# A change to a kernel

A Trainium2 kernel in raw Bass. Each change is traced through the code before it is run; then its result is given, and at the end why.

## The inputs

From the reference program:

~~~python
kernel_name = 'mk_gnn_resnorm_d2_gnn_r8_c187a4'
~~~

The reference program's inputs, by name, type and shape:

~~~text
x: float32 [12500, 64]
src: int32 [200000]
dst: int32 [200000]
edge_attr_16: float32 [200000, 16]
L0_gnn_W1: float32 [144, 64]
L0_gnn_b1: float32 [64]
L0_gnn_W2: float32 [144, 64]
L0_gnn_b2: float32 [64]
L0_gnn_W3: float32 [144, 64]
L0_gnn_b3: float32 [64]
L1_gnn_W1: float32 [64, 64]
L1_gnn_b1: float32 [64]
L1_gnn_W2: float32 [64, 64]
L1_gnn_b2: float32 [64]
~~~

## The kernel

This version passes the check below. Parts that the changes do not touch are left out, as marked.

~~~python
import itertools
from contextlib import ExitStack
import concourse.bass as bass
from concourse import mybir
F32 = mybir.dt.float32
BF16 = mybir.dt.bfloat16
FP8 = mybir.dt.float8e4
FP16 = mybir.dt.float16
U8 = mybir.dt.uint8
I32 = mybir.dt.int32
ALU = mybir.AluOpType
ACT = mybir.ActivationFunctionType
# ... lines 13 to 15 left out
def bass_gnn_resnorm(nc, x, src, dst, edge_attr, W, b, out):
    N, D = x.shape
    E, ED = edge_attr.shape
    P = 128
    TILES = 8
    GROUP = TILES * P
    GROUPS = -(-E // GROUP)
    GROUPS += GROUPS % 2
    WINDOW = 128
    WINDOWS = -(-N // WINDOW)
# ... lines 26 to 29 left out
    BATCH = TURN * TURNS
    BATCHES = -(-N // BATCH)
    NODES = max(BATCHES * BATCH, N - 1 + WINDOW, WINDOWS * WINDOW)
# ... lines 33 to 38 left out
    DENSE = 20
    SCATTERED = (DENSE * BATCH * E // N - GROUP) // (2 * GROUP) * 2
    LOOSE = GROUPS - SCATTERED
    BLOCKS = -(-N // P)
    CHUNKS = 7
    CHUNK = BLOCKS // CHUNKS
# ... lines 45 to 48 left out
    assert BLOCKS == CHUNK * CHUNKS and BLOCKS * P == BATCHES * BATCH and BATCHES == 4 * CHUNKS
# ... lines 50 to 57 left out
    SPAN = 4
    BINS = BATCH // SPAN
    PER_WINDOW = 16
    WIDTH = SPAN * PER_WINDOW
    COLUMNS = BLOCKS * SPAN
    PIECE = BLOCKS * WIDTH
    RING = 6
    BUILT = DENSE * CHUNKS
    assert CHUNKS * WIDTH == BATCH and COLUMNS <= 512
    POSITIONS = DENSE * CHUNKS
# ... lines 68 to 85 left out
    for plan in (first_plan, later_plan):
        plan.group_of = {q: i for i, q in enumerate(plan.group_at)}
        assert len(plan.group_of) == LOOSE
        plan.opens = {d: min(q for q, at in enumerate(plan.chunk_at) if at and at[0] == d) for d in range(DENSE)}
        plan.closes = {d: max(q for q, at in enumerate(plan.chunk_at) if at and at[0] == d) for d in range(DENSE)}
        plan.number = [sum(1 for at in plan.chunk_at[:q] if at) for q in range(plan.span)]
    UNITS = []
    for t in range(first_plan.span):
        if t < SCATTERED:
            UNITS.append((t, t, None))
        if t in first_plan.group_of:
            UNITS.append((t, SCATTERED + first_plan.group_of[t], first_plan.group_of[t]))
    assert sorted(g for _, g, _ in UNITS) == list(range(GROUPS))
    UNIT_OF_GROUP = {g: u for u, (_, g, _) in enumerate(UNITS)}
    EDGE_UNIT_AT = {t: u for u, (t, _, i) in enumerate(UNITS) if i is None}
    LOOSE_UNIT_AT = {t: u for u, (t, _, i) in enumerate(UNITS) if i is not None}
    ADDS_AFTER = list(itertools.accumulate(1 if i is None else 3 for _, _, i in UNITS))
    def units_needed(batch):
        return [UNIT_OF_GROUP[g] for g in range(SCATTERED if batch >= DENSE else 0, need_abs(batch))]
    def first_adds(batch):
        return ADDS_AFTER[max(units_needed(batch))]
    first_plan.start, later_plan.start = {}, {}
    ready = {}
    for batch in range(BATCHES):
        sums = max(UNITS[u][0] for u in units_needed(batch)) + 1
        ready[batch] = max(sums, first_plan.closes[batch] + 1) if batch < DENSE else sums
    at = 0
    for batch in sorted(range(BATCHES), key=lambda batch: ready[batch]):
        at = max(ready[batch], at + 4)
        first_plan.start[batch] = at
    for batch in range(BATCHES):
        later_plan.start[batch] = later_plan.closes[batch] + 1 if batch < DENSE else 0
        if groups_needed(batch):
            later_plan.start[batch] = max(later_plan.start[batch],
                                          later_plan.group_at[groups_needed(batch) - 1] + 1)
    for plan in (first_plan, later_plan):
        plan.order = sorted(range(BATCHES), key=lambda batch: plan.start[batch])
# ... lines 123 to 136 stand in the diff
        def pb(name):
            return ctx.enter_context(nc.psum_tensor(name, [P, 512], F32))
        def sem(name):
            return ctx.enter_context(nc.semaphore(name))
        table_x = nc.dram_tensor("table_x", (BATCHES * BATCH, ROW), BF16).ap()
        table_a = nc.dram_tensor("table_a", (BATCHES * BATCH, ROW), BF16).ap()
        table_b = nc.dram_tensor("table_b", (BATCHES * BATCH, ROW), BF16).ap()
        matrix = nc.dram_tensor("matrix", (DENSE * P, CHUNKS * PIECE), U8).ap()
        key_dram = nc.dram_tensor("key_dram", (SCATTERED * GROUP + P,), F32)
        cut_dram = nc.dram_tensor("cut_dram", (UPPER * P,), I32).ap()
        least_dram = nc.dram_tensor("least_dram", (1, GROUPS), F32).ap()
        wide_dram = nc.dram_tensor("wide_dram", (1, GROUPS), F32).ap()
        broken_dram = nc.dram_tensor("broken_dram", (1, P), F32).ap()
        tables = [table_x, table_a, table_b, table_a, table_b]
        key_flat = key_dram.ap()
        key_rows = key_flat.rearrange("(e o) -> e o", o=1)
# ... lines 153 to 160 left out
        cut_index = sb("cut_index", [BINS, DENSE], I32)
# ... lines 162 to 165 left out
        onehot = sb("onehot", [P, 2, TILES, WINDOW], BF16)
        count_16 = sb("count_16", [P, WINDOW], BF16)
        iota_x = sb("iota_x", [P, COLUMNS], FP16)
        ident = sb("ident", [P, P])
# ... lines 170 to 181 left out
        assert CHUNK * D == 2 * BATCH
# ... lines 183 to 186 left out
        far_onehot = work[:, 0, :, :].rearrange("p k c -> p (k c)")[:, 0:TILES * WINDOW // 2].bitcast(BF16)
        far_onehot = far_onehot.rearrange("p (j w) -> p j w", j=TILES)
        count_i = onehot[:, :, :, :].rearrange("p k j w -> p (k j w)").bitcast(I32)[:, 0:COLUMNS]
# ... lines 190 to 193 left out
        ring_words = RING * (P + COLUMNS) // 2
        ring = build[:, 0:ring_words].bitcast(BF16).rearrange("p (r c) -> p r c", r=RING)
        outside, x_i, lane_i, bin_i, lane_f0, lane_f1, x_f0, x_f1 = (
            build[:, ring_words + n * BINS:ring_words + (n + 1) * BINS] for n in range(8))
        key_i = outside.bitcast(I32)
        x_i, lane_i, bin_i = (of.bitcast(I32) for of in (x_i, lane_i, bin_i))
        lane_f, x_f = (lane_f0, lane_f1), (x_f0, x_f1)
        key_tile = build[0:BINS, ring_words + 8 * BINS:ring_words + 8 * BINS + P]
        assert ring_words + 8 * BINS + P <= 6 * BATCH
# ... lines 203 to 206 left out
        by_group, at = of_words(sums_own, 0, pairs, 2 * GROUP)
        by_group_f, at = of_words(sums_own, at, pairs, 2 * GROUP)
        hot_low, at = of_words(sums_own, 0, P, hot_words)
        at = max(at, 4 * GROUP)
        dst_i, at = of_words(sums_own, at, P, GROUPS * TILES)
        dst_f, at = of_words(sums_own, at, P, GROUPS * TILES)
        line_f, at = of_words(sums_own, at, P, LINE + HALO)
        key_f, at = of_words(sums_own, at, P, LINE + NEAR_HALO)
        step_f, at = of_words(sums_own, at, P, LINE + HALO)
        hot_high, at = of_words(sums_own, at, P, SAMPLES * UPPER // 2 + 1)
        low_f, at = of_words(sums_own, at, P, SAMPLES)
        high_f, at = of_words(sums_own, at, P, SAMPLES)
        high_i, at = of_words(sums_own, at, P, SAMPLES)
        hist, at = of_words(sums_own, at, P, UPPER)
        prefix_a, at = of_words(sums_own, at, P, UPPER)
        prefix_b, at = of_words(sums_own, at, P, UPPER)
        cuts, at = of_words(sums_own, at, P, UPPER)
        cuts_i, at = of_words(sums_own, at, P, UPPER)
        verdict, at = of_words(sums_own, at, P, 12)
        bounds, at = of_words(sums_own, at, pairs, 6)
        below, at = of_words(sums_own, at, P, P)
        ones, at = of_words(sums_own, at, P, P)
        pad, at = of_words(sums_own, at, 1, P)
        assert at <= NODES
        by_group, dst_i, cuts_i, high_i = (of.bitcast(I32) for of in (by_group, dst_i, cuts_i, high_i))
# ... lines 232 to 235 left out
        line_dst, at = of_words(spare, 0, P, LINE + HALO)
        line_src, at = of_words(spare, at, P, LINE + NEAR_HALO)
        bin_line, at = of_words(spare, at, P, LINE + NEAR_HALO)
        lane_line, at = of_words(spare, at, P, LINE + NEAR_HALO)
        near_32, at = of_words(spare, at, P, GROUPS * TILES)
        least_all, at = of_words(spare, at, P, GROUPS)
        assert at <= SLOTS * PIECE // 4
        line_dst, line_src, bin_line, lane_line = (of.bitcast(I32) for of in (line_dst, line_src, bin_line, lane_line))
        near_32 = near_32.rearrange("p (g j) -> p g j", j=TILES)
        count_far, at = of_words(spare, 0, P, WINDOW)
        far, at = of_words(spare, at, P, 2 * TILES)
        far = far.rearrange("p (k j) -> p k j", k=2)
        wide_row, at = of_words(spare, at, 1, GROUPS)
        wide_row = wide_row.bitcast(I32)
        index, at = of_words(spare, at, P, 2 * TILES)
# ... lines 251 to 255 left out
        low_bank = [pb(n) for n in ("window", "side", "conv", "dense_sum")]
        pair_bank = [ctx.enter_context(nc.psum_tensor(f"pair{k}", [P, 2, 512], F32)) for k in range(2)]
        window = [low_bank[0], pair_bank[0][:, 0, :]]
        side = [low_bank[1], pair_bank[0][:, 1, :]]
        conv = [low_bank[2], pair_bank[1][:, 0, :]]
        dense_sum = [low_bank[3], pair_bank[1][:, 1, :]]
        x_banks = low_bank
        names = ("dst_in group_in line_in weights_in const const_i cleared prep least_out least_in "
                 "near_ready onehot_ready summed added group_done edge_spread edge_rest edge_split "
# ... lines 265 to 271 left out
                 "key_landed key_turned decode_step decoded bin_hot bin_done evicted").split()
        S = {n: sem(n) for n in names}
# ... lines 274 to 281 left out
        def before(layer, layers=range(LAYERS)):
            return BATCHES * sum(1 for other in layers if other < layer)
        def reach(eng, s, value):
            if not (isinstance(value, int) and value <= 0):
                eng.wait_ge(s, value)
# ... lines 287 to 294 left out
        class Way:
# ... lines 296 to 301 left out
            def adds(self, layer):
                if self.uneven:
                    return GROUPS + 2 * layer * self.many
                return ADDS_AFTER[-1] + 2 * (layer - 1) * self.many
# ... lines 306 to 315 left out
        UNEVEN, EVEN = Way(True), Way(False)
# ... lines 317 to 324 left out
        def steps_at(stages, plan, q):
            for n, batch in enumerate(plan.order):
                if q - plan.start[batch] in stages:
                    stages[q - plan.start[batch]](n, n % 2, nodes_of(batch))
        def all_pairs(eng, group, start, stop):
            def pair_of(pair):
                for k in range(2):
                    group(pair * 2 + k, k)
# ... lines 333 to 335 left out
        LOAD_SLOT = [j % 2 if j < POSITIONS else j % SLOTS for j in range(LAYERS * POSITIONS)]
        LOAD_AFTER, LOAD_COUNT = [], []
        for j, slot in enumerate(LOAD_SLOT):
            earlier = [i for i in range(max(0, j - 2 * SLOTS), j) if LOAD_SLOT[i] == slot]
            LOAD_AFTER.append(earlier[-1] if earlier else None)
            LOAD_COUNT.append(sum(1 for i in range(j + 1) if LOAD_SLOT[i] == slot))
        def stores_of(layer, batches):
            place = {batch: n for n, batch in enumerate(PLANS[layer].order)}
# ... lines 344 to 349 left out
        def table_chunk(table, c):
            return table[c * CHUNK * P:(c + 1) * CHUNK * P, :].rearrange("(b l) d -> l b d", l=P)
        block = ctx.enter_context(nc.Block())
        @block.sync
        def _(sp):
# ... lines 355 to 384 left out
            for layer in range(LAYERS):
                for half in range(2):
                    c = slice(half * D, (half + 1) * D)
                    if layer < GCN1:
# ... lines 389 to 391 left out
                        for part in range(PARTS):
                            loads.append((edge_w[PART_AT[part]:PART_AT[part] + ED, layer, c],
# ... lines 394 to 398 left out
                    for to, of in loads:
                        sp.dma_start(to, of).then_inc(S["weights_in"], 16)
# ... lines 401 to 408 left out
            sp.dma_start(cut_index[:, :], cut_dram[0:DENSE * BINS].rearrange("(d p) -> p d", p=BINS),
# ... lines 410 to 420 left out
            def both_attributes(pair):
                for k in range(2):
                    attributes(pair * 2 + k, pair * 2 + k, k)
            def sources(layer, g, k):
# ... lines 425 to 427 left out
                of = src[bass.ds(g * GROUP, held * TILES)]
                sp.dma_start(index[0:held, k, :], of.rearrange("(p j) -> p j", j=TILES)).then_inc(fetched[k], 16)
# ... lines 430 to 446 left out
            def counts_load(j):
                layer, number = divmod(j, POSITIONS)
                batch, c = [at for at in PLANS[layer].chunk_at if at][number]
                slot = LOAD_SLOT[j]
# ... lines 451 to 455 left out
                elif LOAD_AFTER[j] is None:
                    for k in range(2):
                        sp.wait_ge(window_stored[k], 16 * len(range(k, BUILT, 2)))
                rows = matrix[batch * P:(batch + 1) * P, :].rearrange("l (v s) -> l v s", v=CHUNKS)
                sp.dma_start(counts[:, slot, :].bitcast(U8).rearrange("p (v s) -> p v s", v=CHUNKS),
                             rows[:, :, c * CHUNK * WIDTH:(c + 1) * CHUNK * WIDTH]).then_inc(counts_landed[slot], 16)
            def window_store(w):
                batch, v = divmod(w, CHUNKS)
                sp.wait_ge(S["evicted"], PER_WINDOW // 2 * (w + 1))
                sp.dma_start(matrix[batch * P:(batch + 1) * P, v * PIECE:(v + 1) * PIECE],
                             counts[:, 2 + w % 2, :].bitcast(U8)).then_inc(window_stored[w % 2], 16)
            def parts_load(layer, c):
                for k, value in enumerate(stores_of(layer - 1, batches_of(c))):
                    reach(sp, stored[k], value)
                sp.dma_start(parts[:, c * CHUNK:(c + 1) * CHUNK, :], table_chunk(tables[layer], c)
                             ).then_inc(parts_landed[c], 16)
            def stores_at(layer, q):
                plan = PLANS[layer]
                for n, batch in enumerate(plan.order):
                    if q - plan.start[batch] == STORE_STEP[layer]:
                        store_of(layer)(n, n % 2, nodes_of(batch), batch == BATCHES - 1)
            def first_attributes(t):
                for of, at in ((LOOSE_UNIT_AT, t + 1), (EDGE_UNIT_AT, t + 2)):
                    if at in of:
                        u = of[at]
                        attributes(u, UNITS[u][1], u % 2)
            sp.wait_ge(S["uneven_ready"], 1)
            is_uneven = sp.value_load(uneven[0:1, 0:1], min_val=0, max_val=1)
            with sp.If(is_uneven > 0):
# ... lines 485 to 487 left out
                for layer in range(LAYERS):
                    for g in range(2):
                        sources(layer, g, g)
                    rounds(sp, lambda pair: [sources(layer, pair * 2 + k, k) for k in range(2)], 1, GROUPS // 2 - 1)
# ... lines 492 to 499 left out
            with sp.If(is_uneven < 1):
# ... lines 501 to 503 left out
                for layer in range(LAYERS):
                    plan = PLANS[layer]
                    for q in range(plan.span):
# ... lines 507 to 509 left out
                        if layer == 0:
                            first_attributes(q)
                            if q < BUILT:
                                window_store(q)
                        at = q + (2 if layer == 0 else SLOTS)
                        until = layer * POSITIONS + (plan.number[at] + 1 if at < plan.span else
# ... lines 516 to 522 left out
                        if layer < LAYERS - 1 and c in EARLY:
                            sp.wait_ge(S["counts_used"], layer * POSITIONS + plan.number[q] + 1)
# ... lines 525 to 531 left out
        def _(pool):
# ... lines 533 to 538 left out
            pool.iota(count_i[:, 0:COLUMNS], pattern=[[1, COLUMNS]], base=0, channel_multiplier=0).then_inc(S["const_i"], 1)
# ... lines 540 to 545 left out
            def gather_keys(d):
                reach(pool, S["key_turned"], d)
                pool.indirect_dma_start(
                    out=key_tile[:, :], out_offset=None, in_=key_rows,
# ... lines 550 to 568 left out
            with pool.If(is_uneven < 1):
# ... lines 570 to 577 left out
                def gather_tile(i, j):
                    if i > 1 and j == 0:
                        pool.wait_ge(S["summed"], LOOSE_UNIT_AT[first_plan.group_at[i - 2]] + 1)
# ... lines 581 to 587 left out
                for t in range(-1, first_plan.span):
                    for of, at in ((LOOSE_UNIT_AT, t), (EDGE_UNIT_AT, t + 1)):
                        if at in of:
                            split_edges(of[at])
                    if t >= 0 and t + CHUNKS in TURN_AT:
                        gather_keys(TURN_AT[t + CHUNKS])
# ... lines 594 to 605 left out
        def _(act):
            def spread_edges(spent):
                def spread(u, k):
                    landings = u // 2 if isinstance(u, int) else (u - k) // 2
                    reach(act, edge_landed[k], landings * 16 + 16)
                    reach(act, spent, u - 1)
                    act.copy(edge_f[:, k, :, 0:ED], edge_in[:, k, :].rearrange("p (j d) -> p j d", d=ED)
                             ).then_inc(S["edge_spread"], 1)
                return spread
# ... lines 615 to 682 left out
            def load_x(c):
                first, last = c * CHUNK * P, min((c + 1) * CHUNK * P, N)
# ... lines 685 to 693 left out
            for c in range(CHUNKS):
                blocks = slice(c * CHUNK, (c + 1) * CHUNK)
                act.wait_ge(x_landed[c % 4], x_loads(c))
                act.copy(parts[:, blocks, 0:D], table_in[c % 4]).then_inc(S["x_high"], 1)
                for q in range(4):
                    first, last = c * CHUNK + q * 4, min(c * CHUNK + q * 4 + 4, (c + 1) * CHUNK)
# ... lines 700 to 706 left out
                if c + 4 < CHUNKS:
                    load_x(c + 4)
            act.wait_ge(S["keys_stored"], 16)
            act.wait_ge(S["cuts_in"], 16)
            act.wait_ge(S["uneven_ready"], 1)
            act.copy(sums_own[:, :], zeros[:, :].to_broadcast((P, NODES))).then_inc(S["zeroed"], 1)
            act.wait_ge(S["const"], CONSTANTS)
            act.wait_ge(S["weights_in"], 16 * WEIGHT_LOADS)
            is_uneven = act.value_load(uneven[0:1, 0:1], min_val=0, max_val=1)
            with act.If(is_uneven > 0):
                all_pairs(act, spread_edges(S["group_done"]), 0, GROUPS // 2)
                for layer in range(LAYERS):
                    step_of = whole_phase(stages(UNEVEN, layer))
                    step_of(0)
                    rounds(act, step_of, 1, HALF)
            with act.If(is_uneven < 1):
# ... lines 723 to 735 stand in the diff
                    for k, value in enumerate(stores_of(layer - 1, batches_of(c))):
                        reach(act, stored[k], value)
                    act.dma_start(parts[:, c * CHUNK:(c + 1) * CHUNK, :], table_chunk(tables[layer], c)
                                  ).then_inc(parts_landed[c], 16)
                spread(0, 0)
                for t in range(first_plan.span):
                    steps_at(stages(EVEN, 0), first_plan, t)
# ... lines 743 to 757 stand in the diff
                    for q in range(POSITIONS):
                        if q < trail(layer - 1):
                            steps_at(stages(EVEN, layer - 1), last, last.span + q)
                            for c in LATE:
                                finished = max(last.start[n] for n in batches_of(c)) + STORE_STEP[layer - 1] + 1
                                if q == max(finished - last.span, 0):
                                    late_parts(layer, c)
                        steps_at(stages(EVEN, layer), later_plan, q)
                for q in range(trail(LAYERS - 1)):
                    steps_at(stages(EVEN, LAYERS - 1), later_plan, POSITIONS + q)
        @block.vector
        def _(dve):
            dve.memset(by_group[96:pairs, :], -1).then_inc(S["cleared"], 1)
            dve.memset(line_src[96:P, LINE:LINE + NEAR_HALO], NOWHERE).then_inc(S["cleared"], 1)
            dve.memset(dst_i[:, FULL * TILES:GROUPS * TILES], -1).then_inc(S["cleared"], 1)
            dve.memset(index_all[:, LOOSE - 1, :], 0).then_inc(S["cleared"], 1)
# ... lines 774 to 780 left out
            dve.tensor_scalar(ident[:, :], count_i[:, 0:P], 0.0, None, ALU.is_equal).then_inc(S["const"], 1)
            dve.tensor_scalar(below[:, :], count_i[:, 0:P], 0.0, None, ALU.is_gt).then_inc(S["const"], 1)
            dve.wait_ge(S["const"], 3)
            dve.tensor_scalar(center.rearrange("p (h j) -> p h j", h=2),
                              ident[D:2 * D, D:2 * D].unsqueeze(1).to_broadcast((D, 2, D)),
# ... lines 786 to 789 left out
            dve.tensor_copy(iota_x[:, :], count_i[:, 0:COLUMNS]).then_inc(S["const"], 1)
# ... lines 791 to 795 left out
            pair = "p (k e) -> p k e"
# ... lines 797 to 799 left out
            dve.tensor_reduce(bounds[:, 2:4], by_group_f.rearrange(pair, k=2), AX.X, ALU.max).then_inc(S["prep"], 1)
# ... lines 801 to 805 left out
            dve.tensor_reduce(bounds[:, 0:2], held.rearrange(pair, k=2), AX.X, ALU.min).then_inc(S["prep"], 1)
# ... lines 807 to 809 left out
            dve.tensor_scalar(bounds[:, 4:6], bounds[:, 2:4], float(WINDOW), None, ALU.is_ge).then_inc(S["prep"], 1)
# ... lines 811 to 831 left out
            then(dve.tensor_scalar(line_dst, line_dst, SPAN - 1, None, ALU.bitwise_and))
            then(dve.scalar_tensor_tensor(out=key_f, in0=line_src, scalar=float(SPAN), in1=line_dst[:, near_own],
# ... lines 834 to 840 left out
            dve.tensor_copy(hist, pair_bank[0][:, 0, 0:UPPER]).then_inc(S["hist_held"], 1)
            dve.wait_ge(S["prefix_ready"], 1)
            then(dve.memset(prefix_a[:, 0:1], 0.0))
            then(dve.tensor_copy(prefix_a[:, 1:UPPER], pair_bank[1][:, 0, 0:UPPER - 1]))
            of, to = prefix_a, prefix_b
            shift_by = 1
            while shift_by < UPPER:
                then(dve.tensor_copy(to[:, 0:shift_by], of[:, 0:shift_by]))
                then(dve.tensor_tensor(to[:, shift_by:UPPER], of[:, shift_by:UPPER], of[:, 0:UPPER - shift_by], ALU.add))
                of, to = to, of
                shift_by *= 2
            then(dve.tensor_tensor(cuts, pair_bank[1][:, 1, 0:UPPER], of, ALU.add))
# ... lines 853 to 900 left out
            for c in range(CHUNKS):
                blocks = slice(c * CHUNK, (c + 1) * CHUNK)
# ... lines 903 to 918 left out
            def spread(targets):
                return targets.unsqueeze(2).to_broadcast((P, TILES, WINDOW))
            def each(row):
                return row.unsqueeze(1).to_broadcast((P, TILES, WINDOW))
            def add_edges(bank, at, done, column=0):
                to = edge_resid[0:WIDE, bass.ds(at, WINDOW)]
                dve.tensor_tensor(to, bank[0:WIDE, column:column + WINDOW], to, ALU.add).then_inc(done, 1)
            def add_rows(bank, at, done, count_before):
                to = sums_own[0:D, bass.ds(at, WINDOW)]
                dve.tensor_tensor(to, bank[0:D, 0:WINDOW], to, ALU.add).then_inc(done, 1)
                dve.wait_ge(done, count_before + 1)
                dve.tensor_tensor(to, bank[D:2 * D, 0:WINDOW], to, ALU.add).then_inc(done, 1)
            def group_place(g):
                return dve.value_load(least_row[0:1, bass.ds(g, 1)], min_val=0, max_val=N - 1)
            def add(way, layer, g, k):
                held = g if layer is None else way.adds(layer) + g * 2
                reach(dve, S["summed"], (0 if layer is None else way.first(layer)) + g + 1)
                reach(dve, S["added"], held)
                at = group_place(g if layer is None else way.origin + g)
                if layer is None:
# ... lines 939 to 949 stand in the diff
                    add_edges(window[0], at, S["added"], WINDOW)
                    add_rows(window[0], at, S["added"], held + 1)
            def add_far(layer, g):
                per = 2 if layer is None else 3
                held = g + 1 if layer is None else UNEVEN.adds(layer) + g * 2 + 2
                first = 0 if layer is None else UNEVEN.first(layer)
                wide = dve.value_load(wide_row[0:1, bass.ds(g, 1)], min_val=0, max_val=1)
                with dve.If(wide > 0):
                    reach(dve, S["added"], held)
                    dve.tensor_scalar(far[:, 0, :], of_group(near_32, g), least_all[:, bass.ds(g, 1)], 1.0,
                                      ALU.add, ALU.add).then_inc(S["far_prep"], 1)
                    dve.tensor_scalar(far[:, 1, :], of_group(near_32, g), float(WINDOW), None,
                                      ALU.is_ge).then_inc(S["far_prep"], 1)
                    dve.tensor_scalar(count_far[:, :], count_16[:, :], 1.0, None, ALU.add).then_inc(S["far_prep"], 1)
                    dve.wait_ge(S["far_prep"], 3)
# ... lines 965 to 967 left out
                    with dve.Fori(0, WINDOWS) as w:
                        dve.wait_ge(S["far_added"], w * per + per)
                        dve.tensor_tensor(far_onehot[:, :, :], each(count_far[:, :]), spread(far[:, 0, :]),
                                          ALU.is_equal).then_inc(S["far_onehot"], 1)
                        dve.wait_ge(S["far_summed"], w + 1)
                        dve.tensor_scalar(count_far[:, :], count_far[:, :], float(WINDOW), None,
                                          ALU.add).then_inc(S["far_added"], 1)
                        if layer is None:
                            add_edges(side[0], w * WINDOW, S["far_added"])
                        else:
                            add_rows(side[0], w * WINDOW, S["far_added"], w * per + per + 1)
# ... lines 979 to 983 left out
            def hot_group(spent, u, g, k):
                reach(dve, spent, u - 1)
                dve.tensor_tensor(onehot[:, k, :, :], each(count_16[:, :]), spread(of_group(near, g)),
# ... lines 987 to 1007 left out
            def last_sums(layer):
                add(UNEVEN, layer, GROUPS - 1, 1)
                add_far(layer, GROUPS - 1)
                dve.wait_ge(S["added"], GROUPS if layer is None else UNEVEN.adds(layer + 1))
# ... lines 1012 to 1101 left out
            dve.wait_ge(S["zeroed"], 2)
            is_uneven = dve.value_load(uneven[0:1, 0:1], min_val=0, max_val=1)
            with dve.If(is_uneven > 0):
                all_pairs(dve, uneven_edges, 0, GROUPS // 2)
                last_sums(None)
                for layer in range(LAYERS):
                    if layer:
                        dve.wait_ge(S["cleared_sums"], layer * BATCHES)
                    all_pairs(dve, uneven_group(layer), 0, GROUPS // 2)
                    last_sums(layer)
                    step_of = whole_phase(stages(UNEVEN, layer))
                    step_of(0)
                    rounds(dve, step_of, 1, HALF)
            with dve.If(is_uneven < 1):
                done = [0]
                def next_step(ins):
# ... lines 1118 to 1127 stand in the diff
                    next_step(dve.tensor_scalar(bin_i, key_i, 16, None, ALU.logical_shift_right))
                    next_step(dve.tensor_copy(x_f[d % 2], x_i))
                    first = d * BINS % P
                    middle = min(BINS, P - first)
                    for begin, end, of in ((0, middle, first), (middle, BINS, first - P)):
                        if begin < end:
                            next_step(dve.scalar_tensor_tensor(
                                out=outside[:, begin:end], in0=bin_i[:, begin:end], scalar=-float(of),
                                in1=count_16[:, begin:end], op0=ALU.add, op1=ALU.not_equal))
                    next_step(dve.scalar_tensor_tensor(out=lane_f[d % 2], in0=outside, scalar=float(2 * P),
                                                       in1=lane_i, op0=ALU.mult, op1=ALU.add))
                def hot_bin(t, i):
                    d, v = divmod(t, CHUNKS)
                    b = v * PER_WINDOW + i
                    number = t * PER_WINDOW + i
                    slot = number % RING
                    reach(dve, S["bin_done"], number - RING + 1)
                    dve.tensor_scalar(ring[:, slot, 0:P], count_16[:, :], lane_f[d % 2][:, b:b + 1], None,
                                      ALU.is_equal).then_inc(S["bin_hot"], 1)
                    dve.tensor_scalar(ring[:, slot, P:P + COLUMNS], iota_x[:, :], x_f[d % 2][:, b:b + 1], None,
                                      ALU.is_equal).then_inc(S["bin_hot"], 1)
                def four_bins(t, i):
                    if t < BUILT:
                        for j in range(4):
                            hot_bin(t, 4 * i + j)
                def unit(u):
                    hot_group(S["summed"], u, UNITS[u][1], u % 2)
                def add_dense(layer, batch, added):
                    to = sums_own[0:D, nodes_of(batch)]
                    D0 = layer * DENSE + batch
                    plan = PLANS[layer]
                    reach(dve, S["counts_used"], layer * POSITIONS + plan.number[plan.closes[batch]] + 1)
                    reach(dve, S["added"], added)
                    bank = dense_sum[0 if layer == 0 else D0 % 2]
                    dve.tensor_tensor(to, bank[0:D, 0:BATCH], to, ALU.add).then_inc(S["dense_added"], 1)
                    dve.wait_ge(S["dense_added"], D0 * 2 + 1)
                    dve.tensor_tensor(to, bank[D:2 * D, 0:BATCH], to, ALU.add).then_inc(S["dense_added"], 1)
                    dve.wait_ge(S["dense_added"], D0 * 2 + 2)
                def adds_at(layer, q, added):
                    for batch in range(DENSE):
# ... lines 1168 to 1191 stand in the diff
                    for q in range(POSITIONS):
                        if q < trail(layer - 1):
                            adds_at(layer - 1, last.span + q, added)
                        if q == later_plan.group_at[0]:
                            dve.wait_ge(S["cleared_sums"], layer * BATCHES)
                        if q - 1 in later_plan.group_of:
                            i = later_plan.group_of[q - 1]
                            add(EVEN, layer, i, i % 2)
                            added = EVEN.adds(layer) + 2 * i + 2
                        if q + 1 in later_plan.group_of:
                            i = later_plan.group_of[q + 1]
                            hot_group(S["summed"], EVEN.first(layer) + i, SCATTERED + i, i % 2)
                        adds_at(layer, q, added)
                        if q < trail(layer - 1):
                            steps_at(stages(EVEN, layer - 1), last, last.span + q)
                        steps_at(stages(EVEN, layer), later_plan, q)
                for q in range(trail(LAYERS - 1)):
                    adds_at(LAYERS - 1, POSITIONS + q, added)
                    steps_at(stages(EVEN, LAYERS - 1), later_plan, POSITIONS + q)
        @block.tensor
        def _(pe):
            pe.wait_ge(S["const"], CONSTANTS)
            for c in range(CHUNKS):
                pe.wait_ge(x_landed[c % 4], x_loads(c))
                for q in range(4):
                    reach(pe, S["x_taken"], 4 * (c - 1) + q + 1)
                    blocks = range(q * 4, min(q * 4 + 4, CHUNK))
                    for i in blocks:
                        ins = pe.transpose(x_banks[q][0:D, (i - q * 4) * P:(i - q * 4 + 1) * P],
                                           table_in[c % 4][:, i, :], ident[:, :])
                    ins.then_inc(S["x_turned"], 1)
                if c == 1:
                    pe.wait_ge(S["hist_hot"], 2)
                    for i in range(SAMPLES):
                        ins = pe.matmul(pair_bank[0][:, 0, 0:UPPER], hot_low[:, i, :], hot_high[:, i, :],
# ... lines 1227 to 1229 left out
                    pe.matmul(pair_bank[1][:, 0, 0:UPPER], ones, hist, start=True, stop=True)
                    pe.matmul(pair_bank[1][:, 1, 0:UPPER], below, hist, start=True, stop=True
# ... lines 1232 to 1236 left out
            def edge_sums(bank, k, hot, column=0):
                for j in range(TILES):
                    ins = pe.matmul(bank[0:D, column:column + WINDOW], edge_bits[:, k, j * WIDE:j * WIDE + D], hot[:, j, :],
                                    start=j == 0, stop=j == TILES - 1)
                return ins
            def high_sums(bank, k, hot, rows):
                for j in range(TILES):
                    pe.matmul(bank[:, 0:WINDOW], row_parts[:, rows, j, 0:2 * D], hot[:, j, :], start=j == 0, stop=False)
            def low_sums(bank, k, hot, rows):
                for j in range(TILES):
                    column = slice((j % 2) * D, (j % 2 + 1) * D)
                    ins = pe.matmul(bank[column, 0:WINDOW], row_parts[:, rows, j, 2 * D:3 * D], hot[:, j, :],
# ... lines 1249 to 1265 left out
            def sums(layer):
                def group(g, k):
                    first = 0 if layer is None else UNEVEN.first(layer)
                    reach(pe, S["onehot_ready"], first + g + 1)
                    if layer is None:
                        reach(pe, S["added"], g - 1)
                        reach(pe, S["edge_split"], g + 1)
                    else:
                        reach(pe, S["added"], UNEVEN.adds(layer) + g * 2 - 2)
# ... lines 1275 to 1279 left out
            def stages(way, layer):
# ... lines 1281 to 1284 left out
                def gate(n):
# ... lines 1286 to 1290 left out
                    if layer == 0:
                        reach(pe, S["added"], first_adds(batch))
                    elif groups_needed(batch):
                        reach(pe, S["added"], EVEN.adds(layer) + 2 * groups_needed(batch))
                def degree(n, k, nodes):
                    if way.single(layer):
                        reach(pe, S["added"], first_adds(PLANS[0].order[n]))
# ... lines 1298 to 1332 left out
                def turn_result(n, k, nodes):
                    reach_alone(pe, S["result_ready"], base + n + 1)
                    for q in range(TURNS):
                        ins = pe.transpose(side[bank[k]][0:TURN, q * D:(q + 1) * D], h_stage[:, k, q * TURN:(q + 1) * TURN],
                                           ident[0:D, 0:D])
                    ins.then_inc(S["turned_ready"], 1)
                return {0: {0: degree, 1: convolve, 2: turn_result},
                        1: {0: degree_and_convolve, 1: turn_result},
                        LN1: {0: convolve, 1: centre, 2: variance, 4: turn_result},
                        GCN1: {0: degree_and_convolve, 2: turn_result},
                        LN2: {0: degree_and_convolve, 2: centre, 3: variance, 5: turn_result}}[layer]
            is_uneven = pe.value_load(uneven[0:1, 0:1], min_val=0, max_val=1)
            with pe.If(is_uneven > 0):
                all_pairs(pe, sums(None), 0, GROUPS // 2)
                for layer in range(LAYERS):
                    if layer:
                        pe.wait_ge(S["result_ready"], before(layer))
                        pe.wait_ge(S["part_rest"], before(layer))
                    all_pairs(pe, sums(layer), 0, GROUPS // 2)
                    pe.wait_ge(S["sums_done"], layer + 2)
                    step_of = whole_phase(stages(UNEVEN, layer))
# ... lines 1354 to 1380 stand in the diff
                    slot = LOAD_SLOT[layer * POSITIONS + PLANS[layer].number[q]]
                    first = q == PLANS[layer].opens[batch] and i == 0
                    pe.matmul(dense_of(layer, batch), parts[:, c * CHUNK + i, 0:2 * D],
                              counts_of(slot, i), start=first, stop=False)
                def dense_of(layer, batch):
                    bank = dense_sum[0 if layer == 0 else (layer * DENSE + batch) % 2]
                    return bank[:, 0:BATCH].rearrange("p (v c) -> p v c", c=WIDTH)
                def counts_of(slot, i):
                    held = counts[:, slot, :].rearrange("p (v b c) -> p v b c", v=CHUNKS, b=CHUNK)
                    return held[:, :, i, :]
                def chunk_ready(layer, q):
                    plan = PLANS[layer]
                    batch, c = plan.chunk_at[q]
                    j = layer * POSITIONS + plan.number[q]
                    D0 = layer * DENSE + batch
                    if batch == 0:
                        reach(pe, parts_landed[c], 16 * layer)
                        pe.wait_ge(S["x_low"], c + 1)
                    pe.wait_ge(counts_landed[LOAD_SLOT[j]], LOAD_COUNT[j] * 16)
                    if q == plan.opens[batch]:
                        reach(pe, S["dense_added"], 2 * (D0 if layer == 0 else max(D0 - 1, DENSE)))
                def chunk_low(layer, q):
                    plan = PLANS[layer]
                    batch, c = plan.chunk_at[q]
                    slot = LOAD_SLOT[layer * POSITIONS + plan.number[q]]
                    for i in range(CHUNK):
                        column = slice((i % 2) * D, (i % 2 + 1) * D)
                        ins = pe.matmul(dense_of(layer, batch)[column, :, :], parts[:, c * CHUNK + i, 2 * D:3 * D],
                                        counts_of(slot, i), start=False,
                                        stop=q == plan.closes[batch] and i >= CHUNK - 2)
# ... lines 1411 to 1436 stand in the diff
                            reach(pe, S["added"], ADDS_AFTER[LOOSE_UNIT_AT[first_plan.group_at[i - 1]]])
                        pe.wait_ge(landed[i % 2], (i // 2 + 1) * TILES * 16)
                        high_sums(window[0], k, onehot[:, k, :, :], i % 2)
                    if has_chunk:
                        chunk_low(0, t)
                    if loose is not None:
                        low_sums(window[0], k, onehot[:, k, :, :], i % 2)
                        edge_sums(window[0], k, onehot[:, k, :, :], WINDOW).then_inc(S["summed"], 1)
                def position(layer, q):
                    chunk_ready(layer, q)
                    for i in range(CHUNK):
                        chunk_high(layer, q, i)
                    if q in later_plan.group_of:
                        g = later_plan.group_of[q]
                        k = g % 2
                        pe.wait_ge(S["onehot_ready"], EVEN.first(layer) + g + 1)
                        reach(pe, S["added"], EVEN.adds(layer) + max(2 * g - 2, 0))
# ... lines 1454 to 1462 left out
                pe.wait_ge(S["evicted"], BUILT * PER_WINDOW // 2)
# ... lines 1464 to 1476 left out
def kernel(**inputs):
# ... lines 1478 to 1483 left out
    for name in _INS:
        a = _np.ascontiguousarray(inputs[name])
        arrays[f"in_{name}_dram"] = a
        args.append(nc.dram_tensor(f"in_{name}_dram", a.shape, _mybir.dt.from_np(a.dtype), kind="ExternalInput").ap())
# ... lines 1488 to 1491 left out
~~~

## The check

Each version is built for the chip and then run in the instruction-level simulator with its race detector on. The run must end, and the outputs must be finite and agree with the reference within bounds. A version can fail by a data race, a semaphore race, a deadlock, NaN or inf, wrong values, a read of memory that it has not written, or a refusal by the build. The simulator fills memory that was never written with NaN and refuses most reads of bytes that still belong to an earlier tile. The race detector takes semaphore waits and drains, with what follows from them, as order. Queue order serves between TensorE's matmuls and transposes, except in the row-tile case below; on another engine it does not order a compute instruction's write after an earlier compute instruction's read, whatever the distance. It also counts as data races, when nothing orders them, two engines on one PSUM bank and 32-partition quadrant, reads included; two matmuls from different row tiles of one tiling mode into one bank and quadrant; and two Pool instructions in which different Q7 cores both read or both write the same 16 partitions, the cores being counted from each operand's start partition. A wait on an engine's compute instruction covers its earlier compute instructions. Most reads of SBUF or PSUM bytes last written under another tensor's name are refused, padding included.

## Change 1, to the kernel above

~~~diff
--- before.py
+++ after.py
@@ -123,14 +123,7 @@
     PLANS = [first_plan] + [later_plan] * (LAYERS - 1)
     def trail(layer):
         return max(PLANS[layer].start.values()) + STORE_STEP[layer] + 3 - PLANS[layer].span
-    PAIRS = []
     TURN_AT = {CHUNKS * d - 3: d for d in range(1, DENSE)}
-    PAIRS.append(("keys", 0))
-    for t in range(BUILT):
-        if t in TURN_AT:
-            PAIRS.append(("keys", TURN_AT[t]))
-        PAIRS.extend(("bins", t * PER_WINDOW // 2 + i) for i in range(PER_WINDOW // 2))
-    PAIR_OF = {use: u for u, use in enumerate(PAIRS)}
     with ExitStack() as ctx:
         def sb(name, shape, dt=F32):
             return ctx.enter_context(nc.sbuf_tensor(name, shape, dt))
@@ -723,13 +716,12 @@
                 spread = spread_edges(S["summed"])
                 def evict(number):
                     w, i = divmod(number, PER_WINDOW // 2)
-                    use = PAIR_OF["bins", number]
                     to = counts[:, 2 + w % 2, :].rearrange("p (b g i c) -> p i b g c", b=BLOCKS, i=2, c=SPAN)
                     act.wait_ge(S["bin_done"], 2 * number + 2)
                     if i == 0:
                         reach(act, window_stored[w % 2], 16 * (w // 2))
                     act.copy(to[:, :, :, i, :],
-                             pair_bank[use % 2][:, :, 0:COLUMNS].rearrange("p i (b c) -> p i b c", c=SPAN),
+                             pair_bank[number % 2][:, :, 0:COLUMNS].rearrange("p i (b c) -> p i b c", c=SPAN),
                              saturate=False).then_inc(S["evicted"], 1)
                 def late_parts(layer, c):
                     act.wait_ge(S["counts_used"], layer * POSITIONS)
@@ -743,15 +735,11 @@
                     if t < BUILT:
                         for i in range(2):
                             evict(t * PER_WINDOW // 2 + i)
-                    if t in LOOSE_UNIT_AT:
-                        spread(LOOSE_UNIT_AT[t], LOOSE_UNIT_AT[t] % 2)
+                    for of, at in ((LOOSE_UNIT_AT, t), (EDGE_UNIT_AT, t + 1)):
+                        if at in of:
+                            spread(of[at], of[at] % 2)
                     if t < BUILT:
-                        for i in range(2, 5):
-                            evict(t * PER_WINDOW // 2 + i)
-                    if t + 1 in EDGE_UNIT_AT:
-                        spread(EDGE_UNIT_AT[t + 1], EDGE_UNIT_AT[t + 1] % 2)
-                    if t < BUILT:
-                        for i in range(5, 8):
+                        for i in range(2, 8):
                             evict(t * PER_WINDOW // 2 + i)
                 for layer in range(1, LAYERS):
                     last = PLANS[layer - 1]
@@ -939,11 +927,10 @@
                     add_edges(window[k], at, S["added"])
                 else:
                     add_rows(window[k], at, S["added"], held)
-            def add_unit(u):
+            def add_unit(u, at):
                 held = ADDS_AFTER[u - 1] if u else 0
                 dve.wait_ge(S["summed"], u + 1)
                 reach(dve, S["added"], held)
-                at = group_place(UNITS[u][1])
                 if UNITS[u][2] is None:
                     add_edges(window[0], at, S["added"], 2 * WINDOW)
                 else:
@@ -1118,10 +1105,11 @@
                     ins.then_inc(S["decode_step"], 1)
                     done[0] += 1
                     dve.wait_ge(S["decode_step"], done[0])
-                def decode(d):
-                    turned_keys = pair_bank[PAIR_OF["keys", d] % 2][:, 0, 0:BINS]
+                def take_keys(d):
+                    turned_keys = low_bank[0][:, 3 * WINDOW:3 * WINDOW + BINS]
                     dve.wait_ge(S["key_turned"], d + 1)
                     dve.tensor_copy(key_i, turned_keys).then_inc(S["decoded"], 1)
+                def decode(d):
                     dve.wait_ge(S["decoded"], d + 1)
                     next_step(dve.tensor_scalar(x_i, key_i, 511, None, ALU.bitwise_and))
                     next_step(dve.tensor_scalar(lane_i, key_i, 9, P - 1, ALU.logical_shift_right, ALU.bitwise_and))
@@ -1168,24 +1156,32 @@
                         if PLANS[layer].closes[batch] + 1 == q:
                             add_dense(layer, batch, added)
                 added = 0
+                places = {}
+                take_keys(0)
                 decode(0)
                 unit(0)
+                places[0] = group_place(UNITS[0][1])
                 for t in range(first_plan.span):
+                    four_bins(t, 0)
                     adds_at(0, t, added)
-                    four_bins(t, 0)
-                    if t in TURN_AT:
-                        decode(TURN_AT[t])
                     four_bins(t, 1)
                     for of, at in ((LOOSE_UNIT_AT, t - 1), (EDGE_UNIT_AT, t)):
                         if at in of:
-                            add_unit(of[at])
+                            add_unit(of[at], places.pop(of[at]))
                             added = ADDS_AFTER[of[at]]
+                    if t in TURN_AT:
+                        take_keys(TURN_AT[t])
                     if t in LOOSE_UNIT_AT:
                         unit(LOOSE_UNIT_AT[t])
                     four_bins(t, 2)
                     if t + 1 in EDGE_UNIT_AT:
                         unit(EDGE_UNIT_AT[t + 1])
+                    for of, at in ((LOOSE_UNIT_AT, t), (EDGE_UNIT_AT, t + 1)):
+                        if at in of:
+                            places[of[at]] = group_place(UNITS[of[at]][1])
                     four_bins(t, 3)
+                    if t in TURN_AT:
+                        decode(TURN_AT[t])
                     steps_at(stages(EVEN, 0), first_plan, t)
                 for layer in range(1, LAYERS):
                     last = PLANS[layer - 1]
@@ -1354,27 +1350,18 @@
                     step_of(0)
                     rounds(pe, step_of, 1, HALF)
             with pe.If(is_uneven < 1):
-                def pair_free(use):
-                    if use > 1:
-                        what, number = PAIRS[use - 2]
-                        if what == "bins":
-                            pe.wait_ge(S["evicted"], number + 1)
-                        else:
-                            pe.wait_ge(S["decoded"], number + 1)
                 def turn_keys(d):
-                    use = PAIR_OF["keys", d]
                     pe.wait_ge(S["key_landed"], 16 * (d + 1))
-                    pair_free(use)
-                    pe.transpose(pair_bank[use % 2][:, 0, 0:BINS], key_tile[:, :], ident[0:BINS, 0:BINS]
+                    pe.transpose(low_bank[0][:, 3 * WINDOW:3 * WINDOW + BINS], key_tile[:, :], ident[0:BINS, 0:BINS]
                                  ).then_inc(S["key_turned"], 1)
                 def sum_bin(t, i):
                     number = t * PER_WINDOW + i
-                    use = PAIR_OF["bins", number // 2]
+                    pair = number // 2
                     slot = number % RING
                     if number % 2 == 0:
-                        pair_free(use)
+                        reach(pe, S["evicted"], pair - 1)
                     pe.wait_ge(S["bin_hot"], 2 * number + 2)
-                    pe.matmul(pair_bank[use % 2][:, number % 2, 0:COLUMNS], ring[:, slot, 0:P],
+                    pe.matmul(pair_bank[pair % 2][:, number % 2, 0:COLUMNS], ring[:, slot, 0:P],
                               ring[:, slot, P:P + COLUMNS], start=True, stop=True).then_inc(S["bin_done"], 1)
                 def chunk_high(layer, q, i):
                     batch, c = PLANS[layer].chunk_at[q]
@@ -1411,26 +1398,28 @@
                     ins.then_inc(S["counts_used"], 1)
                 def first_position(t):
                     has_chunk = first_plan.chunk_at[t] is not None
+                    reach(pe, S["decoded"], 1 + sum(1 for at in TURN_AT if at < t))
+                    if t - 1 in EDGE_UNIT_AT:
+                        reach(pe, S["added"], ADDS_AFTER[EDGE_UNIT_AT[t - 1]])
                     if t in TURN_AT:
                         turn_keys(TURN_AT[t])
                     if t in EDGE_UNIT_AT:
                         u = EDGE_UNIT_AT[t]
                         pe.wait_ge(S["onehot_ready"], u + 1)
                         pe.wait_ge(S["edge_split"], u + 1)
-                        if t - 1 in EDGE_UNIT_AT:
-                            reach(pe, S["added"], ADDS_AFTER[EDGE_UNIT_AT[t - 1]])
                         edge_sums(window[0], u % 2, onehot[:, u % 2, :, :], 2 * WINDOW).then_inc(S["summed"], 1)
-                    if has_chunk:
-                        chunk_ready(0, t)
                     for i in range(PER_WINDOW):
                         if t < BUILT:
                             sum_bin(t, i)
-                        if has_chunk and i < CHUNK:
-                            chunk_high(0, t, i)
+                        if has_chunk and i == PER_WINDOW - CHUNK:
+                            chunk_ready(0, t)
+                        if has_chunk and i >= PER_WINDOW - CHUNK:
+                            chunk_high(0, t, i - (PER_WINDOW - CHUNK))
                     loose = LOOSE_UNIT_AT.get(t)
                     if loose is not None:
                         k = loose % 2
                         i = UNITS[loose][2]
+                        pe.wait_ge(S["decoded"], 1 + sum(1 for at in TURN_AT if at <= t))
                         pe.wait_ge(S["onehot_ready"], loose + 1)
                         pe.wait_ge(S["edge_split"], loose + 1)
                         if i:
~~~

### Trace

1. The hunks, in order.
- `PAIRS` and `PAIR_OF` go; bins alone use the two pair banks.
- `evict` reads `pair_bank[number % 2]`.
- ACT: both `spread` calls move between evictions 1 and 2 of a position.
- `add_unit` takes `at`, a register value loaded earlier.
- `decode` splits into `take_keys` (reads `low_bank[0]`, columns 384 up) and the arithmetic.
- DVE loop: `four_bins(t, 0)` goes before `adds_at`; `take_keys` follows the adds; `group_place` comes early; `decode` comes last.
- PE: `pair_free` goes; `turn_keys` writes `low_bank[0]`; `sum_bin` waits on `evicted`.
- `first_position`: waits on `decoded` and `added` at the head; `chunk_ready` and `chunk_high` start at i = 2; there is a `decoded` wait before `high_sums`.

2. Shapes. `CHUNKS * WIDTH == BATCH` gives 7*64 = 448, so BINS = 112. With BATCHES = 28, BLOCKS = 98, CHUNK = 14 and COLUMNS = 392. Bank 0 now holds rows at 0:128, loose edges at 128:256, scattered edges at 256:384 and keys at 384:496. That is within 512, and no columns overlap. `PER_WINDOW - CHUNK` = 2, so `chunk_high` gets 0 to 13. The transpose is fp32 [112,128] to [128,112], the same operand form as before.

3. Does the transpose disturb an open group in bank 0? The Trainium skill says a first matmul clears written bits for the whole bank and its quadrants, not the data. `turn_keys` comes before `edge_sums` of its position, and the groups of t-1 ended with `low_sums` and `edge_sums`. `high_sums` and `low_sums` have only `chunk_low` between them, in another bank. No group is open, and finished sums keep their data.

4. Bin banks. Pair p uses bank p%2; its former user is p-2, whose eviction makes `evicted` p-1. The line is `reach(pe, S["evicted"], pair - 1)`. Pair 0 and pair 1 wait on nothing there, but `bin_hot` brings DVE past its histogram reads. Pair 2 waits for 1, and pair 1119 for 1118. `evict` waits `bin_done` 2*number+2. ACT and PE meet no unordered pair.

5. Bank 0, keys against adds. Take t = 4 (d = 1), and suppose a loose unit at 3. PE issues `turn_keys(1)` after only `decoded` >= 1, a possible edge `added` and `key_landed`; none of these covers the loose add of 3, which DVE does in iteration 4. Is the collision open? In iteration 4, `four_bins(4, 1)` ends with hot_bin number 71, which waits `bin_done` >= 71-6+1 = 66. That is `sum_bin(4, 1)`, behind `turn_keys` and `edge_sums` on PE. A wait covers earlier instructions, so the add reads after both writes. The last key position, 130, is below BUILT = 140, so bins always exist there. The line that closes it is `reach(dve, S["bin_done"], number - RING + 1)`.

6. The other direction: bank 0 writes after these reads. `take_keys(1)` and the adds lie before `four_bins(4, 2)`, and `sum_bin(4, 8)` waits its `bin_hot`. So `high_sums` at 4 and everything at 5 follow the reads. The head's `decoded` >= 1 + keys before t and the loose wait with `at <= t` say the same again. At a position with a loose unit, its `onehot_ready` comes after the adds of that iteration. The moved `added` wait has its value from iteration t-1.

7. `take_keys(1)` against `edge_sums(4)`: `key_turned` alone would not cover it, but `bin_done` 66 does. For key 0, `first_position(0)` waits `decoded` >= 1 before it touches the bank.

8. `turn_keys(0)` is a new first use of `low_bank[0]`. That bank is `x_banks[0]`, into which PE transposed chunk 6 and from which the x blocks are taken. PE's loop waits `4 * (c - 1) + q + 1`, at most 21 for q = 0 at c = 6, so the taking of chunk 6 is not covered by that loop. Formerly the first bank 0 write was `edge_sums(0)`, covered by `onehot_ready` from DVE after `dve.wait_ge(S["zeroed"], 2)`, and ACT increments `zeroed` after its x loop. The key transpose precedes that DVE work and has `key_landed`. Whether PE waits for all of `x_taken` before this, in lines 1232 to 1236 or around the call, is not printed. This stays the one place no printed line closes.

9. `key_i` shares bytes with `outside`. `take_keys(d)` overwrites them; the previous `decode` waited `decode_step` after every instruction, its last reader included, so the write is ordered. `decode(1)` at t = 4 writes `lane_f[1]` and `x_f[1]`, used from t = 7; positions 4 to 6 use index 0. The reuse of index 1 at d = 3 (t = 18) follows position 13's `hot_bin` reads by DVE order. Is that enough for a write after a read on DVE? `hot_bin` reads at t <= 13 increment `bin_hot`, PE waits it for `bin_done`, and DVE waits that `bin_done` later. So it is ordered.

10. Register places. Iteration t stores loose t and edge t+1; iteration t+1 pops loose t and edge t+1. `places[0]` covers edge 0. Every pop has its entry, and at most a few values are live. `least_row` is not rewritten in between by any printed line.

11. Deadlock. PE at t needs `decoded` and `added` from iteration t-1. `four_bins(t, 0)` waits at most `bin_done` 16t-2, from the previous position. `chunk_ready` after `sum_bin(t, 2)` may wait `dense_added`, done in `adds_at` after `four_bins(t, 0)`; `adds_at` waits `counts_used` of t-1, already issued. `four_bins(t, 1)` needs `bin_done` 16t+2, and `sum_bin(t, 0)` and `(t, 1)` run before `chunk_ready`. `take_keys` needs the head transpose, which PE has issued. No cycle.

12. ACT's earlier `spread` of edge t+1 waits `summed` u-1. With a loose unit at t, u-2 is edge t, summed at the head of PE's position t. Its data was requested by SP at q = t-1, before `window_store(t-1)`, which needs only evictions of earlier positions. ACT is not blocked on its own later evictions.

13. Weighing. Slots, counts, bank sharing and waits agree, and the steady-state collisions close through `bin_done` and `bin_hot`. The riskiest new access is the key transpose into bank 0, closed in the loop by the RING wait of `hot_bin`. Its first use, against the take of the last x chunk, rests on unprinted PE lines; a bank conflict there would be the first failure. On the printed lines the forecast is a pass.

Verdict before the run: it passes the check (chance of passing: 69 in 100).

### Result

The version passed the check. It also gave the right result on a Trainium2 chip.

## Why change 1 passed

A near version failed with a data race:

~~~text
PsumBankConflict: PSUM bank conflict (core 0): PE WRITE(window) and the earlier DVE READ(window) both use PSUM bank 0, partitions 0-31, and nothing orders them: the earlier instruction is DVE instruction #311 and engine PE is only synchronized with DVE instructions through #310.
Prior Instruction I-20959 : DVE TensorCopy wait:S[key_turned]>=2 out=[dt.int32@work_set+1560:[[3584, 128], [1, 112]]] in=[dt.float32@window_set+384:[[512, 128], [1, 112]]]  update:S[decoded]++1
[cut]
~~~

From that version to this one (the hunks that bear on the fault; 3 others are left out):

~~~diff
--- before.py
+++ after.py
@@ -1106,8 +1106,9 @@
                     done[0] += 1
                     dve.wait_ge(S["decode_step"], done[0])
-                def decode(d):
+                def take_keys(d):
                     turned_keys = low_bank[0][:, 3 * WINDOW:3 * WINDOW + BINS]
                     dve.wait_ge(S["key_turned"], d + 1)
                     dve.tensor_copy(key_i, turned_keys).then_inc(S["decoded"], 1)
+                def decode(d):
                     dve.wait_ge(S["decoded"], d + 1)
                     next_step(dve.tensor_scalar(x_i, key_i, 511, None, ALU.bitwise_and))
@@ -1168,4 +1170,6 @@
                             add_unit(of[at], places.pop(of[at]))
                             added = ADDS_AFTER[of[at]]
+                    if t in TURN_AT:
+                        take_keys(TURN_AT[t])
                     if t in LOOSE_UNIT_AT:
                         unit(LOOSE_UNIT_AT[t])
@@ -1396,4 +1399,7 @@
                 def first_position(t):
                     has_chunk = first_plan.chunk_at[t] is not None
+                    reach(pe, S["decoded"], 1 + sum(1 for at in TURN_AT if at < t))
+                    if t - 1 in EDGE_UNIT_AT:
+                        reach(pe, S["added"], ADDS_AFTER[EDGE_UNIT_AT[t - 1]])
                     if t in TURN_AT:
                         turn_keys(TURN_AT[t])
@@ -1416,4 +1420,5 @@
                         k = loose % 2
                         i = UNITS[loose][2]
+                        pe.wait_ge(S["decoded"], 1 + sum(1 for at in TURN_AT if at <= t))
                         pe.wait_ge(S["onehot_ready"], loose + 1)
                         pe.wait_ge(S["edge_split"], loose + 1)
~~~

The easiest place to break is the DVE read of the turned keys from `low_bank[0]`, followed by the next PE write to that bank. The check counts two engines on one PSUM bank and quadrant as a race even in disjoint columns, so columns 384 to 495 give no protection. The PSUM page says such accesses collide too.

In the near version the copy was part of `decode`, whose call, not moved by the printed hunks, stands after `four_bins(t, 3)`. The message names that copy, waiting `key_turned` >= 2, so d = 1 at position 4. PE was synchronized only through DVE #310. That fits `sum_bin(4, 15)` waiting on `bin_hot`, whose producer precedes the copy. The PE write is likely `high_sums` of position 4 or `edge_sums` of position 5; the message does not say which. The near version lacked both `decoded` waits that the diff adds to `first_position`.

Here `take_keys(TURN_AT[t])` runs before `four_bins(t, 2)`. `sum_bin(4, 8)` waits for hot bins issued after the copy, and a wait covers earlier instructions of its engine. The waits before `high_sums` (`at <= t`, value 2 at position 4) and at the next head (`at < t`, value 2 at position 5) order it directly as well. The arithmetic can stay late, since it reads only SBUF.

The trace in hindsight. The forecast was right. Step 6 decided it: the copy and the adds precede `four_bins(4, 2)`, `sum_bin(4, 8)` waits for their successors, and the `decoded` waits repeat the order. Step 5 closed the opposite direction with `bin_done` 66. One detail of step 1 is false: only the edge unit's `spread` moves, since the loose unit's `spread` already stood between evictions 1 and 2. This does not bear on the fault. Step 13 calls the transpose the riskiest access and cites the RING wait; the near run failed instead in the direction of step 6. Step 8 rested on left-out PE lines; the simulator pass settles that the first key transpose meets no unordered take of the last x chunk there. It also bears out, for this run, steps 11 and 12, which found no deadlock.

To carry over. When a small transfer is moved into a PSUM bank shared with other sums, check each read of it against the next write to any column of that bank by another engine, and find the wait whose producer is issued at or after that read.
